# A change to a kernel

A Trainium2 kernel in raw Bass. Each change is traced through the code before it is run; then its result is given, and at the end why.

## The reference

~~~python
import numpy as np
import jax
import jax.numpy as jnp
def _softmax(x, axis=-1):
    return jax.nn.softmax(x, axis=axis)
def _gelu(x):
    return jax.nn.gelu(x, approximate=True)
def _silu(x):
    return jax.nn.silu(x)
def _sigmoid(x):
    return jax.nn.sigmoid(x)
def _layernorm(x, axis=-1, eps=1e-05):
    m = jnp.mean(x, axis=axis, keepdims=True)
    v = jnp.var(x, axis=axis, keepdims=True)
    return (x - m) / jnp.sqrt(v + eps)
def _scatter_add(tgt, idx, src, axis=0):
    return tgt.at[idx].add(src)
def _segment_sum(src, seg, n):
    return jax.ops.segment_sum(src, seg, n)
kernel_name = 'mk_adj_resnorm_d1_adj_r2_4c9645'
def setup_inputs(seed: int=0):
    np.random.seed(seed)
    _w = jnp.asarray
    def _rec_inputs():
        import jax
        import jax.numpy as jnp
        _gk = jax.random.key(seed)
        x = -0.000929 + 1 * jax.random.normal(jax.random.fold_in(_gk, 1), (8, 2048, 64), jnp.float32)
        _w = (1.0 + jnp.arange(2048, dtype=jnp.float32)) ** (-0.5)
        _w = _w / _w.mean()
        _pij = jnp.clip(0.0078125 * _w[:, None] * _w[None, :], 0.0, 1.0)
        _a = jax.random.uniform(jax.random.fold_in(_gk, 2), (8, 2048, 2048)) < _pij
        _a = jnp.logical_or(_a, jnp.eye(2048, dtype=bool))
        _af = _a.astype(jnp.float32)
        _af = _af * jax.random.uniform(jax.random.fold_in(_gk, 3), (8, 2048, 2048), jnp.float32, 0.05, 1)
        adj = _af
        return (x, adj)
    x, adj = _rec_inputs()
    def _L0_gnn_setup():
        import jax, jax.numpy as jnp
        import numpy as np
        B, N, C, R = (4, 2048, 64, 16)
        EPS = 1e-12
        key = jax.random.key(seed)
        k_x, k_w, k_u = jax.random.split(key, 3)
        x = jax.random.normal(k_x, (B, N, C), dtype=jnp.float32)
        W = jax.random.uniform(k_w, (B, N, N), dtype=jnp.float32)
        U = 0.01 * jax.random.normal(k_u, (N, R), dtype=jnp.float32)
        w_scale = jnp.asarray(1.0, dtype=jnp.float32)
        return {'x': x, 'W': W, 'U': U, 'w_scale': w_scale}
    _L0_gnn_all = _L0_gnn_setup()
    _L0_gnn_in = {k: v for k, v in _L0_gnn_all.items() if k in ('U', 'w_scale')}
    del _L0_gnn_all
    return {'x': x, 'adj': adj, 'L0_gnn_U': _L0_gnn_in['U'], 'L0_gnn_w_scale': _L0_gnn_in['w_scale']}
def reference(x, adj, L0_gnn_U, L0_gnn_w_scale):
    import jax
    import jax.numpy as jnp
    def _L0_gnn_ref(x, W, U, w_scale):
        import jax, jax.numpy as jnp
        import numpy as np
        B, N, C, R = (4, 2048, 64, 16)
        EPS = 1e-12
        Ws = 0.5 * (W + jnp.swapaxes(W, -1, -2))
        A = jax.nn.sigmoid(U @ U.T)
        K = Ws * A[None, :, :]
        deg = jnp.maximum(K.sum(axis=-1), EPS)
        d = jax.lax.rsqrt(deg)
        K = K * d[:, :, None] * d[:, None, :]
        return w_scale * jnp.einsum('bnm,bmc->bnc', K, x)
    x = _layernorm(x + _L0_gnn_ref(x, adj, L0_gnn_U, L0_gnn_w_scale), axis=-1)
    return x
_drawn_inputs = setup_inputs
def setup_inputs(seed=0):
    import zlib
    import numpy as np
    out = dict(_drawn_inputs(seed))
    spreads = {}
    factors = {'L0_gnn_U': 64.0}
    for name, (base, spread) in spreads.items():
        noise = np.random.default_rng([zlib.crc32(name.encode()), seed]).standard_normal(out[name].shape)
        drawn = base * np.exp(spread * noise) if base else spread * noise
        out[name] = jnp.asarray(drawn.astype(out[name].dtype))
    for name, factor in factors.items():
        out[name] = (out[name] * factor).astype(out[name].dtype)
    return out
~~~

## The kernel

This version passes the check below.

~~~python
import concourse.bass as bass
from concourse import mybir
from contextlib import ExitStack
def adjacency_resnorm_kernel(nc: bass.Bass, x: bass.AP, adj: bass.AP, U: bass.AP, w_scale: bass.AP, out: bass.AP):
    f32 = mybir.dt.float32
    bf16 = mybir.dt.bfloat16
    ALU = mybir.AluOpType
    ACT = mybir.ActivationFunctionType
    AX = mybir.AxisListType
    P = 128
    B, N, C = x.shape
    RANK = U.shape[1]
    T = N // P
    W = 4
    NS = T // W
    CH = W * P
    HALF = CH // 2
    EPS_DEG = 1e-12
    EPS_LN = 1e-5
    FILLS = []
    for R in range(NS):
        FILLS += [(R, R, (0,)), (R, R, (1, 3)), (R, R, (2,))]
        for S in range(R + 1, NS):
            FILLS += [(R, S, (t,)) for t in range(W)]
    NF = len(FILLS)
    ROWS = [(f, I, S, t, W if I < S else W - t, CH - P if I == S and t == W - 1 else 0)
            for f, (I, S, ts) in enumerate(FILLS) for t in ts]
    NR = len(ROWS)
    a_at = [P * sum(ROWS[r][4] for r in range(n)) for n in range(NR + 1)]
    LAST_FILL = [max(f for f, (I, _, _) in enumerate(FILLS) if I == R) for R in range(NS)]
    POOL_JOINS = [n for n, (_, I, S, t, _, _) in enumerate(ROWS) if I < S and t % 2 == 0]
    DVE_JOINS = [n for n in range(NR) if n not in POOL_JOINS]
    NPJ, NDJ = len(POOL_JOINS), len(DVE_JOINS)
    NFB, NMB, NL = 3, 3, 3
    def up_to(items, n):
        return sum(i < n for i in items)
    HALVES = [(R, S, h) for R in range(NS) for S in range(R + 1, NS) for h in range(2)]
    NH = len(HALVES)
    def fill_of(I, S, t):
        return next(f for f, (i, s, ts) in enumerate(FILLS) if (i, s) == (I, S) and t in ts)
    MIRROR_LAG = 6
    def rows_needed(I, S, t):
        return 1 + max(n for n in range(NR) if ROWS[n][1:3] == (I, S) and (I < S or ROWS[n][3] < t))
    wanted = sorted((ROWS[rows_needed(I, S, t) - 1][0] + MIRROR_LAG, I != S, I, S, t)
                    for S in range(NS) for I in range(S + 1) for t in range(W) if I < S or t)
    MIRRORS, busy = [], -1
    for step, pair, I, S, t in wanted:
        if pair:
            step = max(step, busy + 1)
            busy = step
        MIRRORS.append((step, I, S, t))
    NM = len(MIRRORS)
    NG = NS * (NS // 2)
    GROUP_AT = [26, 29, 33, 37, 45, 45, 48, 54]
    GROUPS_AT = [[(g // (NS // 2), g % (NS // 2)) for g in range(NG) if GROUP_AT[g] == s] for s in range(2 * NF)]
    TURN_Y = [NF + 13, NF + 20]
    COPY_YT = [NF + 12, NF + 18]
    ENTRIES = sorted([(step % NF, step < NF, "mirror", (I, S, t)) for step, I, S, t in MIRRORS]
                     + [(step % NF, False, "turn", (k,)) for k, step in enumerate(TURN_Y)],
                     key=lambda e: e[:2])
    NE = len(ENTRIES)
    def is_last(b):
        return isinstance(b, int) and b == B
    def in_turn(b, e):
        return e[1] if is_zero(b) else not e[1] if is_last(b) else True
    def entries_done(b, j, kinds=("mirror", "turn")):
        of_turn = sum(in_turn(b, e) for e in ENTRIES[:j + 1] if e[2] in kinds)
        if is_zero(b):
            return of_turn
        return b * sum(e[2] in kinds for e in ENTRIES) - sum(not e[1] for e in ENTRIES if e[2] in kinds) + of_turn
    def mirrors_copied(b, j):
        return entries_done(b, j, ("mirror",))
    def is_zero(b):
        return isinstance(b, int) and b == 0
    LAST_PRODUCTS = [(1, 1, 1, 0, W), (6, 2, 0, 0, W), (12, 3, 0, 0, W), (13, 2, 1, 0, 2), (14, 2, 1, 2, W), (18, 3, 1, 0, W)]
    SUM_AT, ROOT_AT, INVERT_AT, SCALE_AT = [18, 28, 35, 43], [21, 29, 36, 45], [20, 28, 36, 43], [16, 29, 41, 45]
    ROW_SUM_LAG = 4
    POOL_SCALE, POOL_ADD, POOL_CENTRE = 15, 24, 28
    DVE_TOTALS, DVE_SQUARES, STD_AT = 26, 29, 34
    LOGITS_FIRST, LOGITS_RATE = 3, 2
    WARM_UP = 26
    ctx = ExitStack()
    with ctx:
        def sb(name, shape, dt=f32):
            return ctx.enter_context(nc.sbuf_tensor(name, shape, dt))
        def sem(name):
            return ctx.enter_context(nc.semaphore(name))
        K = sb("K", [P, NS, NS, W, CH])
        A = sb("A", [P, a_at[NR]])
        L = sb("L", [P, NL, W, HALF])
        Z = sb("Z", [P, T, C])
        HY = sb("HY", [P, 2, T * C])
        H = HY[:, 0, :].rearrange("p (t c) -> p t c", c=C)
        YT = HY[:, 1, :].rearrange("p (k m) -> p k m", m=CH)
        T1 = HY[:, 1, :].rearrange("p (t c) -> p t c", c=C)
        UT = HY[:, :, :].bitcast(bf16)
        UL = K[:, NS - 1, NS - 1, 0:2, :].rearrange("p t m -> p (t m)").bitcast(bf16)
        LOW = slice(2 * RANK, 3 * RANK)
        left, right = (K[:, NS - 1, i, :, :].rearrange("p t m -> p (t m)").rearrange("p (t k r) -> p t k r", t=T, r=RANK)
                       for i in range(2))
        scratch = K[:, NS - 1, 2, :, :].rearrange("p t m -> p (t m)")
        TR = T * RANK
        u_in = scratch[:, 0:TR].rearrange("p (t r) -> p t r", r=RANK)
        rest = scratch[:, TR:2 * TR].rearrange("p (t r) -> p t r", r=RANK)
        high, middle = (scratch[:, 2 * TR + i * TR // 2:2 * TR + (i + 1) * TR // 2].bitcast(bf16)
                        .rearrange("p (t r) -> p t r", r=RANK) for i in range(2))
        lowest = scratch[:, 3 * TR:4 * TR].rearrange("p (t r) -> p t r", r=RANK)
        ident = sb("ident", [P, P])
        deg_parts = sb("deg_parts", [P, T, NS + 1])
        deg = sb("deg", [P, T, 2])
        deg_c = sb("deg_c", [P, T])
        deg_root = sb("deg_root", [P, T])
        dinv = sb("dinv", [P, T])
        ws = sb("ws", [P, 1])
        ws_half = sb("ws_half", [P, 1])
        s_out = sb("s_out", [P, T])
        total = sb("total", [P, T])
        mean = sb("mean", [P, T])
        per_channel = sb("per_channel", [P, T])
        sq_sum = sb("sq_sum", [P, T])
        std = sb("std", [P, T])
        rstd = sb("rstd", [P, T])
        eps_ln = sb("eps_ln", [P, 1])
        Y = ctx.enter_context(nc.psum_tensor("Y", [P, NS // 2, CH], f32))
        FB = ctx.enter_context(nc.psum_tensor("FB", [P, NFB, CH], f32))
        MB = ctx.enter_context(nc.psum_tensor("MB", [P, NMB, CH], f32))
        def block_of(row, t):
            return row[:, P * t:P * (t + 1)]
        def by_node(v, t0=0, t1=T):
            return v[:, t0:t1].unsqueeze(2).broadcast_to([P, t1 - t0, C])
        STACKS = [(0, 0), (1, 0), (1, 1), (1, 2), (1, 3), (0, 1), (0, 2), (0, 3)]
        def stack_bank(i):
            return Y[:, i, :] if i < 2 else FB[:, i - 2, :] if i < 2 + NFB else MB[:, i - 2 - NFB, :]
        def upto_stack(side, c):
            return 1 + STACKS.index((side, c))
        def columns_of(c):
            return slice(CH * c, CH * (c + 1))
        def in_bank(bank, k):
            return (bank.rearrange("p (t h c) -> p t h c", t=W, h=2),
                    T1[:, 2 * W * k:2 * W * (k + 1), :].rearrange("p (h t) c -> p t h c", h=2))
        w_loaded = {(r, c): sem(f"w_loaded{r}{c}") for r in range(NS) for c in range(r, NS)}
        l_loaded = [sem(f"l_loaded{i}") for i in range(NL)]
        z_loaded = [sem(f"z_loaded{r}") for r in range(NS)]
        h_loaded = sem("h_loaded")
        u_loaded = sem("u_loaded")
        ws_loaded = sem("ws_loaded")
        ident_made = sem("ident_made")
        const_made = sem("const_made")
        split_step = sem("split_step")
        left_made = sem("left_made")
        right_made = sem("right_made")
        ut_turned = sem("ut_turned")
        left_copied = sem("left_copied")
        right_copied = sem("right_copied")
        low_zeroed = sem("low_zeroed")
        low_copied = sem("low_copied")
        table_loaded = sem("table_loaded")
        logits_made = sem("logits_made")
        a_made = sem("a_made")
        fill_turned = sem("fill_turned")
        add_done = sem("add_done")
        dve_joined = sem("dve_joined")
        pool_joined = sem("pool_joined")
        row_summed = sem("row_summed")
        entry_turned = sem("entry_turned")
        mirror_copied = sem("mirror_copied")
        y_copied = sem("y_copied")
        deg_summed = sem("deg_summed")
        deg_made = sem("deg_made")
        root_done = sem("root_done")
        dinv_made = sem("dinv_made")
        z_ready = sem("z_ready")
        ws_made = sem("ws_made")
        s_made = sem("s_made")
        product_done = sem("product_done")
        yt_copied = sem("yt_copied")
        h_step = sem("h_step")
        hp_step = sem("hp_step")
        std_done = sem("std_done")
        last_step = sem("last_step")
        last_std = sem("last_std")
        out_stored = sem("out_stored")
        H_STEPS, HP_STEPS, CONSTS, LAST_STEPS, HT = 3, 6, 4, 9, T // 2
        adj_v = adj.rearrange("b (s t p) m -> b s p t m", t=W, p=P)
        x_v = x.rearrange("b (t p) c -> b p t c", p=P)
        out_v = out.rearrange("b (t p) c -> b p t c", p=P)
        block = ctx.enter_context(nc.Block())
        @block.sync
        def _(sp):
            sp.dma_start(u_in, U.rearrange("(t p) r -> p t r", p=P)).then_inc(u_loaded, 16)
            sp.dma_start(ws[:, :], w_scale.broadcast_to([P, 1])).then_inc(ws_loaded, 16)
            def load_square(b, r, c):
                if is_zero(b):
                    if r == NS - 1:
                        sp.wait_ge(logits_made, NR)
                else:
                    sp.wait_ge(product_done, (b - 1) * NG + (NS // 2) * r + c // 2 + 1)
                sp.dma_start(K[:, r, c, :, :], adj_v[b, r, :, :, CH * c:CH * (c + 1)]).then_inc(w_loaded[r, c], 16)
            def load_half(b, R, S, h):
                i = HALVES.index((R, S, h))
                if i >= NL:
                    q_R, q_S, q_h = HALVES[i - NL]
                    sp.wait_ge(fill_turned, b * NF + fill_of(q_R, q_S, 2 * q_h + 1) + 1)
                elif not is_zero(b):
                    q_R, q_S, q_h = HALVES[i - NL + NH]
                    sp.wait_ge(fill_turned, (b - 1) * NF + fill_of(q_R, q_S, 2 * q_h + 1) + 1)
                at = CH * R + HALF * h
                sp.dma_start(L[:, i % NL, :, :], adj_v[b, S, :, :, at:at + HALF]).then_inc(l_loaded[i % NL], 16)
            def load_pair(b, R, S):
                load_half(b, R, S, 0)
                load_square(b, R, S)
                load_half(b, R, S, 1)
            def load_z(b, r):
                if not is_zero(b):
                    sp.wait_ge(product_done, (b - 1) * NG + (NS // 2) * (r + 1))
                sp.dma_start(Z[:, W * r:W * (r + 1), :], x_v[b, :, W * r:W * (r + 1), :]).then_inc(z_loaded[r], 16)
            def load_h(b):
                sp.dma_start(H, x_v[b]).then_inc(h_loaded, 16)
            def store(b):
                sp.wait_ge(hp_step, b * HP_STEPS + HP_STEPS)
                sp.dma_start(out_v[b], H).then_inc(out_stored, 16)
            def batch(b, loads_h, stores):
                load_square(b, 0, 0)
                load_pair(b, 0, 1)
                load_z(b, 0)
                load_pair(b, 0, 2)
                if stores:
                    store(b - 2)
                load_pair(b, 0, 3)
                load_z(b, 1)
                if loads_h:
                    if stores:
                        sp.wait_ge(out_stored, (b - 1) * 16)
                    else:
                        sp.wait_ge(logits_made, NR)
                    load_h(b - 1)
                load_square(b, 1, 1)
                load_pair(b, 1, 2)
                load_z(b, 2)
                load_pair(b, 1, 3)
                load_square(b, 2, 2)
                load_z(b, 3)
                load_pair(b, 2, 3)
                load_square(b, 3, 3)
            batch(0, False, False)
            batch(1, True, False)
            with sp.Fori(2, B) as b:
                batch(b, True, True)
            store(B - 2)
            sp.wait_ge(out_stored, (B - 1) * 16)
            load_h(B - 1)
            for k in range(2):
                sp.wait_ge(last_step, LAST_STEPS * (k + 1))
                sp.dma_start(out_v[B - 1, :, HT * k:HT * (k + 1), :], H[:, HT * k:HT * (k + 1), :]).then_inc(out_stored, 16)
            sp.wait_ge(out_stored, 16 * (B + 1))
        @block.gpsimd
        def _(pool):
            pool.memset(ident[:, :], 0.0).then_inc(ident_made, 1)
            pool.wait_ge(ident_made, 1)
            pool.affine_select(out=ident[:, :], in_=ident[:, :], compare_op=ALU.not_equal, fill=1.0, base=0,
                               pattern=[[-1, P]], channel_multiplier=1).then_inc(ident_made, 1)
            pool.memset(deg_parts[:, :, :], 0.0).then_inc(const_made, 1)
            pool.memset(eps_ln[:, :], EPS_LN).then_inc(const_made, 1)
            pool.memset(deg[:, :, 1], 2.0 * EPS_DEG).then_inc(const_made, 1)
            pool.memset(per_channel[:, :], 1.0 / C).then_inc(const_made, 1)
            pool.memset(UL, 0.0).then_inc(low_zeroed, 1)
            def join(b, n, first):
                _, I, S, t, w, at = ROWS[n]
                if first:
                    pool.wait_ge(a_made, n + 1)
                pool.wait_ge(add_done, b * NR + n + 1)
                pool.tensor_tensor(K[:, I, S, t, :], K[:, I, S, t, :], A[:, a_at[n]:a_at[n + 1]], ALU.mult).then_inc(pool_joined, 1)
            def scale_rows(q, R):
                own = slice(W * R, W * (R + 1))
                pool.wait_ge(dinv_made, q * NS + R + 1)
                pool.wait_ge(z_loaded[R], (q + 1) * 16)
                pool.tensor_tensor(Z[:, own, :], Z[:, own, :], by_node(dinv, W * R, W * (R + 1)), ALU.mult).then_inc(z_ready, 1)
                if R == NS - 1:
                    if is_zero(q):
                        pool.wait_ge(ws_made, 1)
                    pool.tensor_tensor(s_out[:, :], dinv[:, :], ws_half.broadcast_to([P, T]), ALU.mult).then_inc(s_made, 1)
            def scale_products(b):
                pool.wait_ge(y_copied, (b + 1) * (NS // 2))
                pool.wait_ge(s_made, b + 1)
                pool.tensor_tensor(T1, T1, by_node(s_out), ALU.mult).then_inc(hp_step, 1)
            def add_x(b):
                pool.wait_ge(hp_step, b * HP_STEPS + 1)
                pool.wait_ge(h_loaded, b * 16 + 16)
                pool.tensor_tensor(H, H, T1, ALU.add).then_inc(hp_step, 1)
            def centre(b):
                pool.wait_ge(h_step, b * H_STEPS + 1)
                pool.tensor_tensor(mean[:, :], total[:, :], per_channel[:, :], ALU.mult).then_inc(hp_step, 1)
                pool.wait_ge(hp_step, b * HP_STEPS + 3)
                pool.tensor_tensor(H, H, by_node(mean), ALU.subtract).then_inc(hp_step, 1)
                pool.wait_ge(hp_step, b * HP_STEPS + 4)
                pool.tensor_tensor(T1, H, H, ALU.mult).then_inc(hp_step, 1)
            def finish(b):
                pool.wait_ge(h_step, b * H_STEPS + 3)
                pool.tensor_tensor(H, H, by_node(rstd), ALU.mult).then_inc(hp_step, 1)
            def batch(b, first, last):
                for f in range(NF):
                    for R in range(NS):
                        if not last and SCALE_AT[R] == f:
                            scale_rows(b, R)
                        if not first and SCALE_AT[R] == f + NF:
                            scale_rows(b - 1, R)
                    if not first and not last and f == POOL_SCALE:
                        scale_products(b - 1)
                    if not first and not last and f == POOL_ADD:
                        add_x(b - 1)
                    if not first and not last and f == POOL_CENTRE:
                        centre(b - 1)
                    if not last:
                        for n in POOL_JOINS:
                            if ROWS[n][0] == f:
                                join(b, n, first)
                if not first and not last:
                    finish(b - 1)
            batch(0, True, False)
            with pool.Fori(1, B) as b:
                batch(b, False, False)
            batch(B, False, True)
        @block.scalar
        def _(act):
            act.wait_ge(const_made, CONSTS)
            act.activation(std[:, 0:1], eps_ln[:, 0:1], ACT.Sigmoid).then_inc(table_loaded, 1)
            for part, step, source, n in ((0, 1, high, 3), (1, 3, middle, 3), (2, 4, lowest, 2)):
                act.wait_ge(split_step, step)
                act.activation(right[:, :, part::3, :], source.unsqueeze(2).broadcast_to([P, T, n, RANK]),
                               ACT.Copy).then_inc(right_made, 1)
            for c in range(NS):
                act.wait_ge(ut_turned, upto_stack(1, c))
                act.activation(UT[:, 1, columns_of(c)], stack_bank(STACKS.index((1, c))), ACT.Copy).then_inc(right_copied, 1)
            def sigmoid(n):
                act.wait_ge(logits_made, n + 1)
                act.activation(A[:, a_at[n]:a_at[n + 1]], Y[:, n % 2, 0:P * ROWS[n][4]], ACT.Sigmoid).then_inc(a_made, 1)
            def sum_row(b, n):
                _, I, S, t, _, _ = ROWS[n]
                act.wait_ge(pool_joined, b * NPJ + up_to(POOL_JOINS, n) + 1)
                act.activation(K[:, I, S, t, :], K[:, I, S, t, :], ACT.Copy,
                               accum_out=deg_parts[:, W * I + t, S:S + 1]).then_inc(row_summed, 1)
            def copy_mirror(b, j):
                I, S, t = ENTRIES[j][3]
                w = W if I < S else t
                act.wait_ge(entry_turned, entries_done(b, j))
                part = I if I < S else NS
                act.activation(K[:, S, I, t, 0:P * w], MB[:, j % NMB, 0:P * w], ACT.Copy,
                               accum_out=deg_parts[:, W * S + t, part:part + 1]).then_inc(mirror_copied, 1)
            def copy_turned(b, j):
                (k,) = ENTRIES[j][3]
                act.wait_ge(entry_turned, entries_done(b, j))
                bank, place = in_bank(MB[:, j % NMB, :], k)
                act.activation(place, bank, ACT.Copy).then_inc(y_copied, 1)
            def copy_products(b, k):
                early = k == 0 and is_last(b + 1)
                act.wait_ge(product_done, b * NG + NG - NS // 2 + k + 1 - early)
                act.activation(YT[:, k, :], Y[:, k, :], ACT.Copy).then_inc(yt_copied, 1)
            def root(b, R):
                act.wait_ge(deg_made, b * NS + R + 1)
                act.activation(deg_root[:, W * R:W * (R + 1)], deg_c[:, W * R:W * (R + 1)], ACT.Sqrt,
                               scale=0.5).then_inc(root_done, 1)
            def deviation(b):
                act.wait_ge(h_step, b * H_STEPS + 2)
                act.activation(std[:, :], sq_sum[:, :], ACT.Sqrt, bias=eps_ln[:, 0:1], scale=1.0 / C).then_inc(std_done, 1)
            def last_deviation(k):
                act.wait_ge(last_step, LAST_STEPS * k + 7)
                act.activation(std[:, HT * k:HT * (k + 1)], sq_sum[:, HT * k:HT * (k + 1)], ACT.Sqrt, bias=eps_ln[:, 0:1],
                               scale=1.0 / C).then_inc(last_std, 1)
            def batch(b, first, last):
                for s in range(NF):
                    if first:
                        for n in range(NR):
                            if s == 0 and ROWS[n][0] < LOGITS_FIRST or (ROWS[n][0] - LOGITS_FIRST) // LOGITS_RATE == s:
                                sigmoid(n)
                    for R in range(NS):
                        if not last and ROOT_AT[R] == s:
                            root(b, R)
                        if not first and ROOT_AT[R] == s + NF:
                            root(b - 1, R)
                    for k in range(NS // 2):
                        if not first and COPY_YT[k] == s + NF:
                            if last and k == 1:
                                last_deviation(0)
                            copy_products(b - 1, k)
                    for j, (step, own, kind, _) in enumerate(ENTRIES):
                        if step == s and (not first if not own else not last):
                            if kind == "mirror":
                                copy_mirror(b, j)
                            elif not last:
                                copy_turned(b, j)
                    if not last:
                        for n in POOL_JOINS:
                            if ROWS[n][0] + ROW_SUM_LAG == s:
                                sum_row(b, n)
                    if not first and not last and s == STD_AT:
                        deviation(b - 1)
                if not last:
                    for n in POOL_JOINS:
                        if ROWS[n][0] + ROW_SUM_LAG >= NF:
                            sum_row(b, n)
            act.wait_ge(table_loaded, 1)
            batch(0, True, False)
            with act.Fori(1, B) as b:
                batch(b, False, False)
            batch(B, False, True)
            last_deviation(1)
        @block.vector
        def _(dve):
            dve.wait_ge(u_loaded, 16)
            dve.tensor_copy(high, u_in).then_inc(split_step, 1)
            dve.wait_ge(split_step, 1)
            dve.tensor_tensor(rest, u_in, high, ALU.subtract).then_inc(split_step, 1)
            dve.wait_ge(split_step, 2)
            dve.tensor_copy(middle, rest).then_inc(split_step, 1)
            dve.wait_ge(split_step, 3)
            dve.tensor_tensor(lowest, rest, middle, ALU.subtract).then_inc(split_step, 1)
            dve.wait_ge(split_step, 4)
            for t0, t1 in ((0, W), (W, T)):
                for source, k0, k1 in ((high, 0, 3), (middle, 3, 6), (lowest, 6, 8)):
                    dve.tensor_copy(left[:, t0:t1, k0:k1, :],
                                    source[:, t0:t1, :].unsqueeze(2).broadcast_to([P, t1 - t0, k1 - k0, RANK])).then_inc(left_made, 1)
            dve.wait_ge(const_made, CONSTS)
            dve.wait_ge(low_zeroed, 1)
            for c in range(NS):
                dve.wait_ge(ut_turned, upto_stack(0, c))
                dve.tensor_copy(UT[:, 0, columns_of(c)], stack_bank(STACKS.index((0, c)))).then_inc(left_copied, 1)
                dve.wait_ge(right_copied, c + 1)
                dve.tensor_copy(UL[LOW, columns_of(c)], UT[LOW, 1, columns_of(c)]).then_inc(low_copied, 1)
            def add(b, n):
                f, I, S, t, w, at = ROWS[n]
                bank = FB[:, f % NFB, at:at + P * w]
                own = K[:, I, S, t, CH - P * w:CH]
                if I < S and t == 0:
                    dve.wait_ge(w_loaded[I, S], (b + 1) * 16)
                dve.wait_ge(fill_turned, b * NF + f + 1)
                goal = own if n in POOL_JOINS else bank
                dve.tensor_tensor(goal, bank, own, ALU.add).then_inc(add_done, 1)
            def join(b, n, first):
                f, I, S, t, w, at = ROWS[n]
                if first:
                    dve.wait_ge(a_made, n + 1)
                dve.wait_ge(add_done, b * NR + n + 1)
                dve.tensor_tensor_reduce(out=K[:, I, S, t, CH - P * w:CH], in0=FB[:, f % NFB, at:at + P * w],
                                         in1=A[:, a_at[n]:a_at[n + 1]], scale=1.0, scalar=0.0,
                                         op0=ALU.mult, op1=ALU.add,
                                         accum_out=deg_parts[:, W * I + t, S:S + 1]).then_inc(dve_joined, 1)
            LAST_ENTRY = [max((int(not own), j) for j, (_, own, kind, what) in enumerate(ENTRIES)
                              if kind == "mirror" and what[1] == R) for R in range(NS)]
            def sum_degrees(q, R):
                later, j = LAST_ENTRY[R]
                dve.wait_ge(mirror_copied, mirrors_copied(q + later, j))
                rows = [n for n in POOL_JOINS if ROWS[n][1] <= R]
                dve.wait_ge(row_summed, q * NPJ + len(rows))
                dve.wait_ge(dve_joined, q * NDJ + len([n for n in DVE_JOINS if ROWS[n][1] <= R]))
                own = slice(W * R, W * (R + 1))
                dve.tensor_reduce(deg[:, own, 0], deg_parts[:, own, :], AX.X, ALU.add).then_inc(deg_summed, 1)
                dve.wait_ge(deg_summed, q * NS + R + 1)
                dve.tensor_reduce(deg_c[:, own], deg[:, own, :], AX.X, ALU.max).then_inc(deg_made, 1)
            def invert(q, R):
                own = slice(W * R, W * (R + 1))
                dve.wait_ge(root_done, q * NS + R + 1)
                dve.reciprocal(dinv[:, own], deg_root[:, own]).then_inc(dinv_made, 1)
            def totals(b):
                dve.wait_ge(hp_step, b * HP_STEPS + 2)
                dve.tensor_reduce(total[:, :], H, AX.X, ALU.add).then_inc(h_step, 1)
            def square_sums(b):
                dve.wait_ge(hp_step, b * HP_STEPS + 5)
                dve.tensor_reduce(sq_sum[:, :], T1, AX.X, ALU.add).then_inc(h_step, 1)
            def inverse_deviation(b):
                dve.wait_ge(std_done, b + 1)
                dve.reciprocal(rstd[:, :], std[:, :]).then_inc(h_step, 1)
            def finish_half(k):
                t0, t1 = HT * k, HT * (k + 1)
                part_h, part_t = H[:, t0:t1, :], T1[:, t0:t1, :]
                steps = LAST_STEPS * k
                j = next(j for j, e in enumerate(ENTRIES) if e[2:] == ("turn", (k,)))
                dve.wait_ge(entry_turned, entries_done(B, j))
                bank, place = in_bank(FB[:, k, :], k)
                by_block = s_out[:, t0:t1].rearrange("p (h t) -> p t h", h=2).unsqueeze(3).broadcast_to([P, W, 2, C])
                dve.tensor_tensor(place, bank, by_block, ALU.mult).then_inc(last_step, 1)
                dve.wait_ge(last_step, steps + 1)
                dve.tensor_tensor(part_h, part_h, part_t, ALU.add).then_inc(last_step, 1)
                dve.wait_ge(last_step, steps + 2)
                dve.tensor_reduce(total[:, t0:t1], part_h, AX.X, ALU.add).then_inc(last_step, 1)
                dve.wait_ge(last_step, steps + 3)
                dve.tensor_scalar(mean[:, t0:t1], total[:, t0:t1], 1.0 / C, None, ALU.mult).then_inc(last_step, 1)
                dve.wait_ge(last_step, steps + 4)
                dve.tensor_tensor(part_h, part_h, by_node(mean, t0, t1), ALU.subtract).then_inc(last_step, 1)
                dve.wait_ge(last_step, steps + 5)
                dve.tensor_tensor(part_t, part_h, part_h, ALU.mult).then_inc(last_step, 1)
                dve.wait_ge(last_step, steps + 6)
                dve.tensor_reduce(sq_sum[:, t0:t1], part_t, AX.X, ALU.add).then_inc(last_step, 1)
                dve.wait_ge(last_std, k + 1)
                dve.reciprocal(rstd[:, t0:t1], std[:, t0:t1]).then_inc(last_step, 1)
                dve.wait_ge(last_step, steps + 8)
                dve.tensor_tensor(part_h, part_h, by_node(rstd, t0, t1), ALU.mult).then_inc(last_step, 1)
            def batch(b, first, last):
                for f in range(NF):
                    if not last:
                        rows = [n for n in range(NR) if ROWS[n][0] == f]
                        for n in rows:
                            add(b, n)
                        for n in rows:
                            if n in DVE_JOINS:
                                join(b, n, first)
                    for R in range(NS):
                        if not last and SUM_AT[R] == f:
                            sum_degrees(b, R)
                        if not first and SUM_AT[R] == f + NF:
                            sum_degrees(b - 1, R)
                        if not last and INVERT_AT[R] == f:
                            invert(b, R)
                        if not first and INVERT_AT[R] == f + NF:
                            invert(b - 1, R)
                    if not first and not last and f == DVE_TOTALS:
                        totals(b - 1)
                    if not first and not last and f == DVE_SQUARES:
                        square_sums(b - 1)
                if not first and not last:
                    inverse_deviation(b - 1)
            dve.wait_ge(ws_loaded, 16)
            dve.tensor_scalar(ws_half[:, :], ws[:, :], 0.5, None, ALU.mult).then_inc(ws_made, 1)
            dve.wait_ge(ws_made, 1)
            batch(0, True, False)
            with dve.Fori(1, B) as b:
                batch(b, False, False)
            batch(B, False, True)
            dve.wait_ge(s_made, B)
            dve.wait_ge(h_loaded, 16 * B)
            for k in range(2):
                finish_half(k)
        @block.tensor
        def _(pe):
            pe.wait_ge(ident_made, 2)
            for i in range(WARM_UP):
                pe.transpose(block_of(Y[:, 0, :], i % W), ident[:, :], ident[:, :])
            def turn_stack(i):
                side, c = STACKS[i]
                if side == 0:
                    pe.wait_ge(left_made, 3 if c == 0 else 6)
                else:
                    pe.wait_ge(right_made, 3)
                stack = (left, right)[side].rearrange("p t k r -> p t (k r)")
                for t in range(W):
                    last = pe.transpose(block_of(stack_bank(i), t), stack[:, W * c + t, :], ident[:, :])
                last.then_inc(ut_turned, 1)
            for i in range(1 + NS):
                turn_stack(i)
            def logits(n):
                _, I, S, t, w, _ = ROWS[n]
                pe.wait_ge(left_copied, I + 1)
                pe.wait_ge(low_copied, I + 1)
                pe.wait_ge(right_copied, S + 1)
                if n >= 2:
                    pe.wait_ge(a_made, n - 1)
                columns = slice(CH * (S + 1) - P * w, CH * (S + 1))
                pe.matmul(Y[:, n % 2, 0:P * w], block_of(UT[:, 0, CH * I:CH * (I + 1)], t), UT[:, 1, columns],
                          start=True, stop=False)
                pe.matmul(Y[:, n % 2, 0:P * w], block_of(UL[:, CH * I:CH * (I + 1)], t), UT[:, 1, columns],
                          start=False, stop=True).then_inc(logits_made, 1)
                if n == 1:
                    for i in range(1 + NS, 2 * NS):
                        turn_stack(i)
            def bank_free(b, f):
                if f < NFB:
                    if is_zero(b):
                        pe.wait_ge(right_copied, f + 2)
                        return
                    b, f = b - 1, f + NF
                before = max(n for n in range(NR) if ROWS[n][0] == f - NFB)
                if before in DVE_JOINS:
                    pe.wait_ge(dve_joined, b * NDJ + up_to(DVE_JOINS, before + 1))
                else:
                    pe.wait_ge(add_done, b * NR + before + 1)
            def turn(b, f):
                I, S, ts = FILLS[f]
                if I < S:
                    i = HALVES.index((I, S, ts[0] // 2))
                    pe.wait_ge(l_loaded[i % NL], (b * (NH // NL) + i // NL + 1) * 16)
                elif 0 in ts:
                    pe.wait_ge(w_loaded[I, I], (b + 1) * 16)
                bank_free(b, f)
                for t in ts:
                    at = CH - P if I == S and t == W - 1 else 0
                    for k in range(W if I < S else W - t):
                        if I < S:
                            lower = block_of(L[:, i % NL, k, :], t % 2)
                        else:
                            lower = block_of(K[:, S, S, t + k, :], t)
                        last = pe.transpose(block_of(FB[:, f % NFB, at:CH], k), lower, ident[:, :])
                last.then_inc(fill_turned, 1)
            def mirror_bank(b, j):
                before = next((i for i in range(j - NMB, -1, -NMB) if in_turn(b, ENTRIES[i])), None)
                if before is None:
                    if is_zero(b):
                        pe.wait_ge(left_copied, NS)
                        return
                    b, before = b - 1, max(i for i in range(NE) if (i - j) % NMB == 0)
                if ENTRIES[before][2] == "mirror":
                    pe.wait_ge(mirror_copied, mirrors_copied(b, before))
                else:
                    pe.wait_ge(y_copied, (b - 1) * (NS // 2) + ENTRIES[before][3][0] + 1)
            def mirror(b, j):
                _, own, _, (I, S, t) = ENTRIES[j]
                q = b if own else b - 1
                rows = rows_needed(I, S, t)
                pe.wait_ge(dve_joined, q * NDJ + up_to(DVE_JOINS, rows))
                if I < S:
                    pe.wait_ge(row_summed, q * NPJ + up_to(POOL_JOINS, rows))
                mirror_bank(b, j)
                for k in range(W if I < S else t):
                    last = pe.transpose(block_of(MB[:, j % NMB, :], k), block_of(K[:, I, S, k, :], t), ident[:, :])
                last.then_inc(entry_turned, 1)
            def turn_products(b, j):
                (k,) = ENTRIES[j][3]
                pe.wait_ge(yt_copied, (b - 1) * (NS // 2) + k + 1)
                bank = FB[:, k, :] if is_last(b) else MB[:, j % NMB, :]
                if not is_last(b):
                    mirror_bank(b, j)
                for t in range(W):
                    last = pe.transpose(block_of(bank, t), block_of(YT[:, k, :], t), ident[:, :])
                last.then_inc(entry_turned, 1)
            def products(q, R, k, t0=0, t1=W):
                if k == 0:
                    pe.wait_ge(z_ready, q * NS + R + 1)
                if R == 0:
                    if is_zero(q):
                        pe.wait_ge(a_made, NR)
                    else:
                        pe.wait_ge(yt_copied, (q - 1) * (NS // 2) + k + 1)
                for t in range(t0, t1):
                    for h in range(2):
                        last = pe.matmul(Y[C * h:C * (h + 1), k, :], Z[:, W * R + t, :], K[:, R, 2 * k + h, t, :],
                                         start=(R == 0 and t == 0), stop=(R == NS - 1 and t == W - 1))
                if t1 == W:
                    last.then_inc(product_done, 1)
            def batch(b, first, last):
                for s in range(NF):
                    if last:
                        for step, R, k, t0, t1 in LAST_PRODUCTS:
                            if step == s:
                                products(b - 1, R, k, t0, t1)
                    elif not first:
                        for R, k in GROUPS_AT[s + NF]:
                            products(b - 1, R, k)
                    if not last:
                        for R, k in GROUPS_AT[s]:
                            products(b, R, k)
                    if first:
                        for n in range(NR):
                            if s == 0 and ROWS[n][0] < LOGITS_FIRST or (ROWS[n][0] - LOGITS_FIRST) // LOGITS_RATE == s:
                                logits(n)
                    if not last:
                        turn(b, s)
                    for j, (step, own, kind, _) in enumerate(ENTRIES):
                        if step == s and (not first if not own else not last):
                            if kind == "mirror":
                                mirror(b, j)
                            else:
                                turn_products(b, j)
            batch(0, True, False)
            with pe.Fori(1, B) as b:
                batch(b, False, False)
            batch(B, False, True)
_INS = ["x", "adj", "L0_gnn_U", "L0_gnn_w_scale"]
def kernel(**inputs):
    import numpy as _np
    import concourse.bacc as _bacc
    from concourse import mybir as _mybir
    from concourse.bass_utils import run_bass_kernel_spmd as _run
    nc = _bacc.Bacc("TRN2", target_bir_lowering=False, num_devices=1, dynamic_dma_scratch_size=1024)
    arrays, args = {}, []
    for name in _INS:
        a = _np.ascontiguousarray(inputs[name])
        if a.ndim == 0:
            a = a.reshape(1)
        arrays[f"in_{name}"] = a
        args.append(nc.dram_tensor(f"in_{name}", a.shape, _mybir.dt.from_np(a.dtype), kind="ExternalInput").ap())
    shape = tuple(inputs["x"].shape)
    args.append(nc.dram_tensor("out_0", shape, _mybir.dt.float32, kind="ExternalOutput").ap())
    adjacency_resnorm_kernel(nc, *args)
    r = _run(nc, [arrays], core_ids=[0])
    return r.results[0]["out_0"]
~~~

## The check

Each version is built for the chip and then run in the instruction-level simulator with its race detector on. The run must end, and the outputs must be finite and agree with the reference within bounds. A version can fail by a data race, a semaphore race, a deadlock, NaN or inf, wrong values, a read of memory that it has not written, or a refusal by the build. The simulator fills memory that was never written with NaN and refuses most reads of bytes that still belong to an earlier tile.

## Change 1, to the kernel above

~~~diff
--- before.py
+++ after.py
@@ -78,7 +78,7 @@
     POOL_SCALE, POOL_ADD, POOL_CENTRE = 15, 24, 28
     DVE_TOTALS, DVE_SQUARES, STD_AT = 26, 29, 34
     LOGITS_FIRST, LOGITS_RATE = 3, 2
-    WARM_UP = 26
+    WARM_UP = 18
     ctx = ExitStack()
     with ctx:
         def sb(name, shape, dt=f32):
@@ -128,6 +128,7 @@
             return row[:, P * t:P * (t + 1)]
         def by_node(v, t0=0, t1=T):
             return v[:, t0:t1].unsqueeze(2).broadcast_to([P, t1 - t0, C])
+        PARTS = [slice(0, W), slice(W, T)]
         STACKS = [(0, 0), (1, 0), (1, 1), (1, 2), (1, 3), (0, 1), (0, 2), (0, 3)]
         def stack_bank(i):
             return Y[:, i, :] if i < 2 else FB[:, i - 2, :] if i < 2 + NFB else MB[:, i - 2 - NFB, :]
@@ -322,18 +323,26 @@
             batch(B, False, True)
         @block.scalar
         def _(act):
-            act.wait_ge(const_made, CONSTS)
-            act.activation(std[:, 0:1], eps_ln[:, 0:1], ACT.Sigmoid).then_inc(table_loaded, 1)
-            for part, step, source, n in ((0, 1, high, 3), (1, 3, middle, 3), (2, 4, lowest, 2)):
-                act.wait_ge(split_step, step)
-                act.activation(right[:, :, part::3, :], source.unsqueeze(2).broadcast_to([P, T, n, RANK]),
-                               ACT.Copy).then_inc(right_made, 1)
-            for c in range(NS):
-                act.wait_ge(ut_turned, upto_stack(1, c))
-                act.activation(UT[:, 1, columns_of(c)], stack_bank(STACKS.index((1, c))), ACT.Copy).then_inc(right_copied, 1)
             def sigmoid(n):
                 act.wait_ge(logits_made, n + 1)
                 act.activation(A[:, a_at[n]:a_at[n + 1]], Y[:, n % 2, 0:P * ROWS[n][4]], ACT.Sigmoid).then_inc(a_made, 1)
+            act.wait_ge(const_made, CONSTS)
+            act.activation(std[:, 0:1], eps_ln[:, 0:1], ACT.Sigmoid).then_inc(table_loaded, 1)
+            def stack_right(i, *parts):
+                for part, step, source in parts:
+                    act.wait_ge(split_step, 4 * i + step)
+                    goal = right[:, PARTS[i], part::3, :]
+                    act.activation(goal, source[:, PARTS[i]].unsqueeze(2).broadcast_to(goal.shape), ACT.Copy).then_inc(right_made, 1)
+            stack_right(0, (0, 1, high), (1, 3, middle), (2, 4, lowest))
+            stack_right(1, (0, 1, high))
+            for c in range(NS):
+                if c == 1:
+                    stack_right(1, (1, 3, middle), (2, 4, lowest))
+                    act.wait_ge(table_loaded, 1)
+                    for n in range(2):
+                        sigmoid(n)
+                act.wait_ge(ut_turned, upto_stack(1, c))
+                act.activation(UT[:, 1, columns_of(c)], stack_bank(STACKS.index((1, c))), ACT.Copy).then_inc(right_copied, 1)
             def sum_row(b, n):
                 _, I, S, t, _, _ = ROWS[n]
                 act.wait_ge(pool_joined, b * NPJ + up_to(POOL_JOINS, n) + 1)
@@ -369,7 +378,7 @@
             def batch(b, first, last):
                 for s in range(NF):
                     if first:
-                        for n in range(NR):
+                        for n in range(2, NR):
                             if s == 0 and ROWS[n][0] < LOGITS_FIRST or (ROWS[n][0] - LOGITS_FIRST) // LOGITS_RATE == s:
                                 sigmoid(n)
                     for R in range(NS):
@@ -398,7 +407,6 @@
                     for n in POOL_JOINS:
                         if ROWS[n][0] + ROW_SUM_LAG >= NF:
                             sum_row(b, n)
-            act.wait_ge(table_loaded, 1)
             batch(0, True, False)
             with act.Fori(1, B) as b:
                 batch(b, False, False)
@@ -406,19 +414,22 @@
             last_deviation(1)
         @block.vector
         def _(dve):
+            def stack_left(tiles):
+                for source, k0, k1 in ((high, 0, 3), (middle, 3, 6), (lowest, 6, 8)):
+                    part = left[:, tiles, k0:k1, :]
+                    dve.tensor_copy(part, source[:, tiles].unsqueeze(2).broadcast_to(part.shape)).then_inc(left_made, 1)
             dve.wait_ge(u_loaded, 16)
-            dve.tensor_copy(high, u_in).then_inc(split_step, 1)
-            dve.wait_ge(split_step, 1)
-            dve.tensor_tensor(rest, u_in, high, ALU.subtract).then_inc(split_step, 1)
-            dve.wait_ge(split_step, 2)
-            dve.tensor_copy(middle, rest).then_inc(split_step, 1)
-            dve.wait_ge(split_step, 3)
-            dve.tensor_tensor(lowest, rest, middle, ALU.subtract).then_inc(split_step, 1)
-            dve.wait_ge(split_step, 4)
-            for t0, t1 in ((0, W), (W, T)):
-                for source, k0, k1 in ((high, 0, 3), (middle, 3, 6), (lowest, 6, 8)):
-                    dve.tensor_copy(left[:, t0:t1, k0:k1, :],
-                                    source[:, t0:t1, :].unsqueeze(2).broadcast_to([P, t1 - t0, k1 - k0, RANK])).then_inc(left_made, 1)
+            for i, tiles in enumerate(PARTS):
+                dve.tensor_copy(high[:, tiles], u_in[:, tiles]).then_inc(split_step, 1)
+                dve.wait_ge(split_step, 4 * i + 1)
+                dve.tensor_tensor(rest[:, tiles], u_in[:, tiles], high[:, tiles], ALU.subtract).then_inc(split_step, 1)
+                dve.wait_ge(split_step, 4 * i + 2)
+                dve.tensor_copy(middle[:, tiles], rest[:, tiles]).then_inc(split_step, 1)
+                dve.wait_ge(split_step, 4 * i + 3)
+                dve.tensor_tensor(lowest[:, tiles], rest[:, tiles], middle[:, tiles], ALU.subtract).then_inc(split_step, 1)
+                if i == 0:
+                    dve.wait_ge(split_step, 4)
+                    stack_left(tiles)
             dve.wait_ge(const_made, CONSTS)
             dve.wait_ge(low_zeroed, 1)
             for c in range(NS):
@@ -426,6 +437,9 @@
                 dve.tensor_copy(UT[:, 0, columns_of(c)], stack_bank(STACKS.index((0, c)))).then_inc(left_copied, 1)
                 dve.wait_ge(right_copied, c + 1)
                 dve.tensor_copy(UL[LOW, columns_of(c)], UT[LOW, 1, columns_of(c)]).then_inc(low_copied, 1)
+                if c == 0:
+                    dve.wait_ge(split_step, 8)
+                    stack_left(PARTS[1])
             def add(b, n):
                 f, I, S, t, w, at = ROWS[n]
                 bank = FB[:, f % NFB, at:at + P * w]
@@ -539,12 +553,12 @@
                 if side == 0:
                     pe.wait_ge(left_made, 3 if c == 0 else 6)
                 else:
-                    pe.wait_ge(right_made, 3)
+                    pe.wait_ge(right_made, 3 if c == 0 else 6)
                 stack = (left, right)[side].rearrange("p t k r -> p t (k r)")
                 for t in range(W):
                     last = pe.transpose(block_of(stack_bank(i), t), stack[:, W * c + t, :], ident[:, :])
                 last.then_inc(ut_turned, 1)
-            for i in range(1 + NS):
+            for i in range(2):
                 turn_stack(i)
             def logits(n):
                 _, I, S, t, w, _ = ROWS[n]
@@ -559,7 +573,7 @@
                 pe.matmul(Y[:, n % 2, 0:P * w], block_of(UL[:, CH * I:CH * (I + 1)], t), UT[:, 1, columns],
                           start=False, stop=True).then_inc(logits_made, 1)
                 if n == 1:
-                    for i in range(1 + NS, 2 * NS):
+                    for i in range(2, 2 * NS):
                         turn_stack(i)
             def bank_free(b, f):
                 if f < NFB:
~~~

### Trace

1. The diff, hunk by hunk.
 - `WARM_UP` 26 → 18: fewer throwaway transposes into Y bank 0.
 - `PARTS = [slice(0, W), slice(W, T)]`: tiles 0-3 and 4-15.
 - scalar prologue: `sigmoid` is defined earlier. The three full `right` copies become six partial ones on `split_step` and `right_made`. `sigmoid(0)` and `sigmoid(1)` move between right copies c=0 and c=1, and the `table_loaded` wait moves with them.
 - scalar batch: the sigmoid loop starts at 2.
 - vector prologue: the U split runs per part, `split_step` ends at 8, and the second `stack_left` comes after the c=0 copies.
 - tensor: the right stacks wait for `right_made` 3 or 6. Two stacks are turned up front and six after `logits(1)`.

2. Vector split, by hand. Part 0: `high` brings `split_step` to 1, wait 1, `rest` 2, wait 2, `middle` 3, wait 3, `lowest` 4, wait 4, then `stack_left` brings `left_made` to 3. Part 1: `high` 5, wait 5, `rest` 6, wait 6, `middle` 7, wait 7, `lowest` 8. Is any same-engine read left without a wait? The Trainium skill's VectorE page says the DRAIN does not protect a read after write. Each read inside a part has its wait, and the last one, `lowest` of part 1, is read after `dve.wait_ge(split_step, 8)`. Part 1 of `high` and `middle` is covered by the same wait.

3. Scalar reads of the split. `act.wait_ge(split_step, 4 * i + step)` gives 1, 3, 4 for part 0 and 5, 7, 8 for part 1. These are exactly the counts after `high`, `middle` and `lowest` of that part. All increments come from the vector engine in its order, so a count has one meaning. While scalar reads `high` tiles 0-3 (64 bf16, 128 bytes), vector writes tiles 4-15, which start at byte 128 of the same region. The byte ranges are disjoint.

4. Shapes. `right[:, PARTS[0], 0::3, :]` is [128, 4, 3, 16], with k = 0, 3, 6. Start 1 takes 1, 4, 7, and start 2 takes 2, 5, giving n = 3, 3, 2 as in the removed list. `source[:, PARTS[i]]` is [128, 4 or 12, 16]. `unsqueeze(2)` and broadcast to `goal.shape` match in every other dimension. Partial indexing of an AP already occurs in `x_v[b]`. The `left` copies have k widths 3, 3, 2, totalling 8. Operands are SBUF, bf16 or f32 into f32, with three free dimensions as in the removed calls, so no new kind of operand appears.

5. Does the tensor engine read stack bytes that are still being written? `turn_stack(0)` waits `left_made` 3 and reads `left` tiles 0-3, whose three copies are done. `turn_stack(1)` waits `right_made` 3. Scalar's first three increments are all of part 0, and the fourth, `stack_right(1, (0, 1, high))`, writes tiles 4-15. One tile is 128 floats and t is outermost, so tiles 0-3 end at float 512 and the writes begin there. Stacks 2, 3, 4 are (1,1), (1,2), (1,3): `right_made` 6 covers both parts. Stacks 5-7 are side 0 with c>0: `left_made` 6.

6. Y banks. Stack 0 goes to Y bank 0, stack 1 to Y bank 1. `logits(0)` overwrites bank 0: `left_copied` >= 1 says the vector copy has read it. `logits(1)` overwrites bank 1: `right_copied` >= 1 (S=0) says scalar has read it. Stacks 2-4 go to FB 0-2 and 5-7 to MB 0-2, all untouched so far, so turning them while scalar reads Y shares no bank. `logits(2)` reuses bank 0 behind `a_made` 1, and `logits(3)` bank 1 behind `a_made` 2. The warm-up writes only Y bank 0 on the tensor engine itself, whose matmuls the TensorE page keeps in program order, so 18 or 26 makes no difference to data.

7. Could the interleaving lock up? Vector after the split: waits `ut_turned` 1, copies (`left_copied` 1), waits `right_copied` 1, copies UL (`low_copied` 1), waits 8, and finishes `left_made` 6. Scalar: right copies up to `right_made` 4 need only `split_step` 5, which vector reaches without waiting on scalar. Then it waits `ut_turned` 2 and copies (`right_copied` 1), `right_made` 6, `table_loaded` 1, then `logits_made` 1. Tensor: `ut_turned` reaches 2 with counts 3 and 3. `logits(0)` and `logits(1)` need `left_copied` 1, `low_copied` 1, `right_copied` 1, all produced before scalar's sigmoid wait. No cycle exists here.

8. The middle. After `logits(1)`, tensor turns stacks 2-7. These need `right_made` 6, placed ahead of scalar's sigmoids, and `left_made` 6, placed ahead of vector's wait for `ut_turned` 6 at c=1. Scalar at c=1 waits `ut_turned` 3, at c=3 waits 5. `logits(2)` wants `a_made` 1, already issued by scalar before c=1. `logits(4)` is fill 3, (0,1,t=0), and wants `right_copied` 2 plus `a_made` 3. `sigmoid(2)` comes only in the batch, after all four right copies. Those need only stacks 2-4 turned, which precede `logits(2)` on tensor, so `a_made` 3 follows.

9. Is each sigmoid issued exactly once, in order? Fills 0-2 carry rows 0-3, and the s=0 condition also takes fills 3 and 4, so rows 0-5. Rows 0 and 1 moved out and `range(2, NR)` holds the rest. `a_made` still counts row n as n+1. Both early sigmoids write `A`, an allocation of its own with no alias to K or HY. `logits(0)` reads UT and UL columns 0-511, while later writes go to columns 512 and up.

10. Later holders of the prologue banks and bytes. `bank_free(0, f)` for f<3 waits `right_copied` f+2: FB f held stack (1, f+1), whose copy is number f+2. `mirror_bank` at batch 0 waits `left_copied` 4, covering MB 0-2. `load_square` for row 3, which overwrites UL, waits `logits_made` NR. That follows every stack turn, which follows all six left and six right copies, hence every scratch read. UL's last low copy is required by the I=3 logits. The first load of H also waits NR.

11. UL zeroing: `low_zeroed` is still waited before the first UL write, and logits waits `low_copied`, so the Pool memset precedes tensor reads. Matmul operands and start flags are unchanged, so the logits have the same values.

12. Weighing. No count is out of step, no bank is shared early and no cycle was found. The riskiest new access is `logits(1)` and the early `sigmoid(1)` on Y bank 1, which has just held stack (1,0). It is closed by `pe.wait_ge(right_copied, S + 1)` and `act.wait_ge(logits_made, n + 1)`. Next is the stack read of tiles 4-15, closed by `3 if c == 0 else 6`. The version is expected to pass.

Verdict before the run: it passes the check (chance of passing: 95 in 100).

### Result

The version passed the check. It also gave the right result on a Trainium2 chip.

## Why change 1 passed

A near version deadlocked:

~~~text
DeadlockException: Deadlock detected!
simulate(): machine quiescent with 19 timeline(s) still parked — deadlock:
  core 0 I-1061: parked on SemWait { wait: SyncWait { sync_type: semaphore, id: 125, ant_name: Some("ut_turned"), wait_mode: sem_ge_imm, wait_value: Some(6), wait_reg: None }, receive_overhead_ns: 7 }
  core 0 I-1729: parked on SemWait { wait: SyncWait { sync_type: semaphore, id: 132, ant_name: Some("a_made"), wait_mode: sem_ge_imm, wait_value: Some(1), wait_reg: None }, receive_overhead_ns: 29 }
[cut]
~~~

From that version to this one:

~~~diff
--- before.py
+++ after.py
@@ -324,4 +324,7 @@
         @block.scalar
         def _(act):
+            def sigmoid(n):
+                act.wait_ge(logits_made, n + 1)
+                act.activation(A[:, a_at[n]:a_at[n + 1]], Y[:, n % 2, 0:P * ROWS[n][4]], ACT.Sigmoid).then_inc(a_made, 1)
             act.wait_ge(const_made, CONSTS)
             act.activation(std[:, 0:1], eps_ln[:, 0:1], ACT.Sigmoid).then_inc(table_loaded, 1)
@@ -336,9 +339,9 @@
                 if c == 1:
                     stack_right(1, (1, 3, middle), (2, 4, lowest))
+                    act.wait_ge(table_loaded, 1)
+                    for n in range(2):
+                        sigmoid(n)
                 act.wait_ge(ut_turned, upto_stack(1, c))
                 act.activation(UT[:, 1, columns_of(c)], stack_bank(STACKS.index((1, c))), ACT.Copy).then_inc(right_copied, 1)
-            def sigmoid(n):
-                act.wait_ge(logits_made, n + 1)
-                act.activation(A[:, a_at[n]:a_at[n + 1]], Y[:, n % 2, 0:P * ROWS[n][4]], ACT.Sigmoid).then_inc(a_made, 1)
             def sum_row(b, n):
                 _, I, S, t, _, _ = ROWS[n]
@@ -376,5 +379,5 @@
                 for s in range(NF):
                     if first:
-                        for n in range(NR):
+                        for n in range(2, NR):
                             if s == 0 and ROWS[n][0] < LOGITS_FIRST or (ROWS[n][0] - LOGITS_FIRST) // LOGITS_RATE == s:
                                 sigmoid(n)
@@ -405,5 +408,4 @@
                         if ROWS[n][0] + ROW_SUM_LAG >= NF:
                             sum_row(b, n)
-            act.wait_ge(table_loaded, 1)
             batch(0, True, False)
             with act.Fori(1, B) as b:
@@ -571,5 +573,5 @@
                 pe.matmul(Y[:, n % 2, 0:P * w], block_of(UL[:, CH * I:CH * (I + 1)], t), UT[:, 1, columns],
                           start=False, stop=True).then_inc(logits_made, 1)
-                if n == W - 1:
+                if n == 1:
                     for i in range(2, 2 * NS):
                         turn_stack(i)
~~~

The easiest place to break is the third logits call. `pe.wait_ge(a_made, n - 1)` asks for `a_made` 1 at n = 2, while scalar's c = 1 copy waits for `ut_turned` 3.

In this version `if n == 1:` turns stacks 2-7 before that wait. Scalar also issues `sigmoid(0)` and `sigmoid(1)` under `if c == 1:`, ahead of its `ut_turned` wait. Those two need only `logits_made` 1 and 2, which rest on the first left, low and right copies.

The near version had `if n == W - 1:`, so stacks 2-7 came after logits(3). Its first sigmoid stood in `batch(0, True, False)`, behind all four right copies. Tensor therefore parked on `a_made` 1 (likely I-1729), and vector's c = 1 parked on `ut_turned` 6 (likely I-1061). Scalar's own wait for `ut_turned` 3 closes the cycle, but it is not in the printed part of the message.

By the code, either edit alone opens the cycle (not run). With early sigmoids, logits(2) and logits(3) get `a_made` 1 and 2. With early turns, scalar finishes its copies first. The deciding rule comes from the code: each engine's stream stops at an unmet wait, and the message confirms it.

The trace in hindsight. The forecast was right. Step 8 decided it: stacks 2-7 are turned after `logits(1)`, `right_made` 6 stands ahead of the sigmoids, and `a_made` 1 is issued before scalar waits for `ut_turned` 3. Step 7 cleared the part before it. The recount agrees: `upto_stack` gives 3 to 5 for the later right stacks and 6 to 8 for the left ones, rows 0-5 fall at s = 0, and `a_made` 3 comes from `sigmoid(2)`. The pass settles the doubts on the partial shapes, the early Y bank 1 reuse and the split of tiles 0-3 from 4-15. No step rested on left-out lines.

To carry over. When prologue work is moved between in-order engine streams, list for each engine the waits in their new order and follow each one that reuses a bank (here, among others, `a_made` 1) back through the other engines, checking that its producer does not sit behind work that the waiting engine issues later.
